# Gated cross-attention with seven-product projections and top-2 routed LoRA layer

A Trainium2 kernel in raw Bass, and a series of changes to it. Each change is traced through the code, then its result is given.

The kernel projects context tokens to values in four groups of seven block products (`M1` to `M7`), runs attention over sixteen head pairs, projects the result back, and adds a base layer plus top-2 routed low-rank experts. For the projections each fp32 operand is split into a high part by ScalarE and a low part by VectorE, and TensorE accumulates three passes in PSUM. VectorE and GpSimd form the sums of quarters in small buffers such as `sv` and `tt`, and VectorE adds product parts into `stage`, which SP's DMAs spill to `v_dram`. There is no automatic ordering: every engine has its own stream, and counting semaphores such as `sv_ok`, `wv_lo_ok`, `vd_ok` and `v_stored` order each write against its readers.

## The inputs

The reference program's inputs, by name, type and shape:

~~~text
x: float32 [8, 128, 512]
ctx_4096: float32 [8, 128, 512]
mask_BxSxS2_bk0: bool [8, 128, 128]
g_xattn: float32 [1]
g_ffn: float32 [1]
L0_xattn_position_bias: float32 [32, 128, 128]
L0_xattn_ln_weight: float32 [512]
L0_xattn_w_q: float32 [4096, 512]
L0_xattn_w_k: float32 [4096, 512]
L0_xattn_w_v: float32 [4096, 512]
L0_xattn_w_out: float32 [512, 4096]
L0_ffn_W_base: float32 [512, 512]
L0_ffn_b_base: float32 [512]
L0_ffn_W_router: float32 [8, 512]
L0_ffn_A: float32 [8, 16, 512]
L0_ffn_B: float32 [8, 512, 16]
~~~

## The kernel

This version passes the check below. Parts that the changes do not touch are left out, as marked.

~~~python
from contextlib import ExitStack
import concourse.bass as bass
from concourse import mybir
F32 = mybir.dt.float32
F32R = mybir.dt.float32r
BF16 = mybir.dt.bfloat16
U8 = mybir.dt.uint8
U32 = mybir.dt.uint32
ALU = mybir.AluOpType
ACT = mybir.ActivationFunctionType
AX = mybir.AxisListType
P = 128
B = 8
D = 512
DC = D // P
H = 32
HALF = B // 2
W = HALF * P
PAIRS = H // 2
STEPS = 4 * PAIRS
E = 8
R = 16
ER = E * R
LW = ER + E
EPS = 1e-5
SCALING = 32 / R
MASKED = 1e30
WARM_UP = 30
M1, M2, M3, M4, M5, M6, M7 = range(7)
VORD = (M1, M2, M5, M6, M7, M3, M4)
UORD = (M1, M2, M6, M5, M7, M3, M4)
NP = 7
GROUPS = 4
HT = ((0, 0), (1, 1), (0, 1), (1, 0))
STEP_OF = {ht: j for j, ht in enumerate(HT)}
SLOT_PRODUCTS = ((2, 2), (1, 2), (2, 2), (1, 2))
WRING = 4
VRING = 5
ORING = 4
EARLY = 5
EARLY_PAIRS = 3
LAST_PAIRS = 4
ROUTE_SHIFTED = 3
ROUTE_STEPS = 19
X_SPLITS = {(2, 1): (0,), (2, 2): (1,), (2, 3): (2,), (2, 4): (3,), (2, 5): (4,), (2, 6): (5,), (3, 0): (6,)}
def flamingo_block(nc, x, ctx_t, mask, gates, bias, ln_w, w_qk, w_v, w_o, w_base, w_lora, w_up, b_base, out):
    v_dram = nc.dram_tensor("v_spill", (PAIRS, 2, 2, P, HALF, P), F32, kind="Internal").ap()
    at_dram = nc.dram_tensor("at_spill", (PAIRS, P, 2, 2, W), F32, kind="Internal").ap()
    stack = ExitStack()
    with stack:
        def sb(name, shape, dt=F32, on=stack):
            return on.enter_context(nc.sbuf_tensor(name, shape, dt))
        def sem(name):
            return stack.enter_context(nc.semaphore(name))
        mask8 = sb("mask8", [P, B, P], U8)
        mneg = sb("mneg", [P, B, P], BF16)
        ident = sb("ident", [P, P])
        allowed = sb("allowed", [P, B])
        lnw = sb("lnw", [P, DC])
        gate = sb("gate", [P, 2])
        tg = sb("tg", [P, 2])
        half_pow = sb("half_pow", [P, 2, HALF])
        stats = sb("stats", [P, B, 6])
# ... lines 64 to 72 left out
        with first:
# ... lines 74 to 81 left out
            raw_v = sb("raw_v", [P, 2, 2, 2, W], on=first)
            wv = sb("wv", [P, 2, 2, 2, W], F32R, on=first)
            sv = sb("sv", [P, 2, 2, W], on=first)
            v_tmp = sb("v_tmp", [P, 2, HALF, W], on=first)
# ... lines 86 to 140 left out
        bank = [stack.enter_context(nc.psum_tensor(f"bank{n}", [P, W], F32)) for n in range(8)]
# ... lines 142 to 174 left out
        x1t_ps, x1t_hi_ok, x1t_lo_ok = sem("x1t_ps"), sem("x1t_hi_ok"), sem("x1t_lo_ok")
        lora_ps, route, lexp_ok, hw_ok = [sem(n) for n in ("lora_ps", "route", "lexp_ok", "hw_ok")]
        hwt_ps, hwt_hi_ok, hwt_lo_ok, y_ps, y_ok = [sem(n) for n in ("hwt_ps", "hwt_hi_ok", "hwt_lo_ok", "y_ps", "y_ok")]
        stored = sem("stored")
        ctx_raw = tok[:, :].rearrange("p (h c n) -> p h c n", h=2, c=DC)
        x_f = tok[:, :].rearrange("p (c n) -> p c n", c=DC)
        tt = [xs[:, 0:2, :], xs[:, 2:4, :]]
        def ctx_q(c, n):
            return ctx_raw[:, n, 2 * c:2 * c + 2, :]
        def x_q(c, n):
            return x_f[:, 2 * c:2 * c + 2, W * n:W * n + W]
        def token_source(quarter, m):
            return {M1: quarter(0, 0), M2: quarter(1, 0), M3: quarter(1, 1), M4: tt[1], M5: tt[0], M6: tt[1], M7: tt[0]}[m]
        def x_of(t):
            return x_raw[t // HALF][:, t % HALF, :]
        def by_chunk(weights):
            return weights.rearrange("p k (c n) -> p c k n", c=2)
        def by_pair(weights):
            return weights.rearrange("p c (k n) -> p c k n", k=2)
        def first_wv(c):
            return raw_v[:, 0, 0, :, 2 * P * c:2 * P * c + 2 * P]
        def first_split(n, c):
            return wv[:, 0, n, c, :].rearrange("p (k n) -> p k n", k=2)
        def raw_v_q(r, c):
            return raw_v[:, r, c, :, :]
        def wv_source(m):
            return {M1: raw_v_q(0, 0), M2: raw_v_q(0, 1), M3: sv[:, 1, :, :], M4: raw_v_q(1, 1),
                    M5: sv[:, 0, :, :], M6: sv[:, 1, :, :], M7: sv[:, 0, :, :]}[m]
        def raw_q(p, r, c):
            return raw[:, p % 2, r, :, c, :]
        def wq_source(p, m):
            return {M1: raw_q(p, 0, 0), M2: raw_q(p, 0, 1), M3: sq[:, 1, :, :], M4: raw_q(p, 1, 1),
                    M5: sq[:, 0, :, :], M6: sq[:, 1, :, :], M7: sq[:, 2, :, :]}[m]
        def cols(k):
            return slice(P * k, P * k + P)
        def v_evac(g, m, t):
            at = {M1: 0, M5: 1, M6: 2, M4: 3, M2: 0, M7: 1, M3: 2}[m]
            return (16 if m in (M1, M5, M6, M4) else 12) * g + 4 * at + t + 1
        def evac(p, m, w):
            at = {M1: 0, M6: 1, M5: 2, M4: 3, M2: 0, M7: 1, M3: 2}[m]
            return (8 if m in (M1, M5, M6, M4) else 6) * p + 2 * at + w + 1
        def unit_of(p, m):
            return NP * p + UORD.index(m)
        def three_passes(pe, dst, pairs, first=True, last=True):
            n, total = 0, 3 * len(pairs)
            for (l_hi, l_lo), (r_hi, r_lo) in pairs:
                for a, b in ((l_hi, r_hi), (l_hi, r_lo), (l_lo, r_hi)):
                    mm = pe.matmul(dst, a, b, start=first and n == 0, stop=last and n == total - 1, skip_group_check=True)
                    n += 1
            return mm
        STAGE_ORDER = (M2, M7, M3, M4)
        def stage_use(g, m):
            return 4 * g + STAGE_ORDER.index(m)
        def slot_products(s):
            if s < STEPS - 4:
                return SLOT_PRODUCTS[s % 4][0] + 1, SLOT_PRODUCTS[s % 4][1]
            return (1, 1) if s == STEPS - 4 else (0, 1)
        QUARTER = {M2: (0, 0), M7: (1, 1), M3: (0, 1), M4: (1, 0)}
        QSTEP = {m: STEP_OF[QUARTER[m]] for m in QUARTER}
        block = stack.enter_context(nc.Block())
        @block.sync
        def _(sp):
            def load_wv(g, r, c):
                own = w_v[4 * g + 2 * r:4 * g + 2 * r + 2, :, W * c:W * c + W]
                sp.dma_start(raw_v[:, r, c, :, :], own.rearrange("k p n -> p k n")).then_inc(wv_in[r][c], 16)
            def load_ctx(c, n):
                sp.dma_start(ctx_q(c, n), ctx_t[n, :, 2 * c:2 * c + 2, :]).then_inc(ctx_in[c, n], 16)
            for c, b_in, a_in in ((0, b11_in, a11_in), (1, ctx_in[0, 0], wv_in[0][0])):
                sp.dma_start(ctx_raw[:, 0, c, :], ctx_t[0, :, c, :]).then_inc(b_in, 16)
                sp.dma_start(first_wv(c), w_v[0:2, :, 2 * P * c:2 * P * c + 2 * P].rearrange("k p n -> p k n")).then_inc(a_in, 16)
            load_ctx(1, 0)
            load_wv(0, 0, 1)
            load_ctx(0, 1)
            load_wv(0, 1, 0)
            load_wv(0, 1, 1)
            load_ctx(1, 1)
            sp.dma_start(lnw[:, :], ln_w).then_inc(small_in, 16)
            sp.dma_start(gate[:, :], gates).then_inc(small_in, 16)
# ... lines 253 to 255 left out
            def store_v(g, m):
                r, n = QUARTER[m]
                for t in range(HALF):
                    if m == M4:
                        sp.wait_ge(va_ok, v_evac(g, m, t))
                    else:
                        sp.wait_ge(vd_ok, v_evac(g, m, t))
                    first_pair = 4 * g + 2 * r
                    dst = v_dram[first_pair:first_pair + 2, :, n, :, t, :].rearrange("q h p d -> p (q h) d")
                    sp.dma_start(dst, stage[:, t, :, :]).then_inc(v_stored[t], 16)
            def load_wq(p):
                for r in range(2):
                    sp.dma_start(raw[:, p % 2, r, :, :, :].rearrange("p w c n -> p (w c n)"),
                                 w_qk[2 * p + r, :, :]).then_inc(wq_in[p % 2][r], 16)
            def load_bias(p):
                sp.dma_start(bias_sb[:, p % 2, :, :], bias[p, :, :, :]).then_inc(bias_in[p % 2], 16)
            def load_v(s):
                h, n = HT[s % 4]
                sp.dma_start(v_sb[:, s % VRING, :, :], v_dram[s // 4, h, n, :, :, :]).then_inc(v_in[s % VRING], 16)
            for g in range(GROUPS):
                more = g + 1 < GROUPS
                store_v(g, M2)
                if more:
                    sp.wait_ge(sv_ok, 4 * g + 3)
                    sp.wait_ge(wv_lo_ok, NP * g + 1)
                    load_wv(g + 1, 0, 0)
                    load_wv(g + 1, 1, 0)
                else:
                    sp.wait_ge(xb_lo_ok, NP)
                    load_wq(0)
# ... lines 286 to 289 left out
                if more:
                    sp.wait_ge(sv_ok, 4 * g + 4)
                    sp.wait_ge(wv_lo_ok, NP * g + 2)
                    load_wv(g + 1, 0, 1)
                store_v(g, M3)
                if more:
                    sp.wait_ge(wv_lo_ok, NP * g + NP)
                    load_wv(g + 1, 1, 1)
                store_v(g, M4)
# ... lines 299 to 302 left out
            def load_o(q):
                for h in range(2):
                    if q:
                        sp.wait_ge(o_lo_ok, 4 * (q - 1) + 2 * h + 2)
                    sp.dma_start(raw_at[:, h, :], at_dram[q, :, h, :, :].rearrange("p t n -> p (t n)")).then_inc(o_in[h], 16)
                    sp.dma_start(raw_wo[:, h, :], w_o[q, :, D * h:D * h + D]).then_inc(o_in[h], 16)
            for p in range(PAIRS):
# ... lines 310 to 312 left out
                for j in range(4):
# ... lines 314 to 317 left out
                    if s + VRING < STEPS:
                        sp.wait_ge(a_ps, s + 1)
                        load_v(s + VRING)
                    if j == 2 and p + 2 < PAIRS:
                        sp.wait_ge(bm_ok, 4 * p + 4)
                        load_bias(p + 2)
# ... lines 324 to 326 left out
                    if (p, j) == (PAIRS - 2, 1):
                        load_o(1)
                    if (p, j) == (PAIRS - 2, 3):
                        load_o(2)
                    if (p, j) == (PAIRS - 1, 1):
                        load_o(3)
            for n in range(2):
                sp.wait_ge(at_stored[n], 16 * STEPS // 2)
            load_o(4)
            sp.dma_start(acc[:, :, :], x).then_inc(x2_in, 16)
            load_o(5)
            sp.dma_start(raw_base[:, :, :].rearrange("p c n -> p (c n)"), w_base).then_inc(base_in, 16)
            load_o(6)
            sp.dma_start(raw_lora[:, :, :].rearrange("p c n -> p (c n)"), w_lora).then_inc(lora_in, 16)
            sp.dma_start(raw_up[:, :], w_up).then_inc(up_in, 16)
            sp.dma_start(bb[:, :], b_base).then_inc(bb_in, 16)
            for q in range(7, PAIRS):
                load_o(q)
            for t in range(B):
                sp.wait_ge(y_ok, t + 1)
                sp.dma_start(out[:, t, :], acc[:, t, :]).then_inc(stored, 16)
            sp.wait_ge(stored, 16 * B)
        @block.gpsimd
        def _(pool):
            pool.memset(ident[:, :], 0.0).then_inc(ident_zero, 1)
            pool.wait_ge(ident_zero, 1)
            pool.affine_select(out=ident[:, :], in_=ident[:, :], compare_op=ALU.not_equal, fill=1.0,
                               base=0, pattern=[[-1, P]], channel_multiplier=1).then_inc(ident_ok, 1)
            for e in range(E):
                pool.memset(expert[:, e:e + 1], float(e)).then_inc(consts_ok, 1)
            pool.memset(half_pow[:, :, :], -0.5).then_inc(consts_ok, 1)
            steps = [0]
            def link(op):
                op.then_inc(pool_chain, 1)
                steps[0] += 1
                pool.wait_ge(pool_chain, steps[0])
            def token_sum(n, quarter, ok, lo_ok):
                if n == 1:
                    pool.tensor_tensor(tt[0], quarter(0, 1), quarter(0, 0), ALU.subtract).then_inc(ok, 1)
                if n == 2:
                    pool.wait_ge(ok, 1)
                    pool.tensor_tensor(tt[1], quarter(1, 1), tt[0], ALU.subtract).then_inc(ok, 1)
                if n == 3:
                    pool.wait_ge(ok, 2)
                    pool.wait_ge(lo_ok, VORD.index(M5) + 1)
                    pool.tensor_tensor(tt[0], quarter(1, 1), quarter(0, 1), ALU.subtract).then_inc(ok, 1)
                if n == 4:
                    pool.wait_ge(lo_ok, VORD.index(M6) + 1)
                    pool.tensor_tensor(tt[1], quarter(1, 0), tt[1], ALU.subtract).then_inc(ok, 1)
            def rms_scales(h):
                own = slice(HALF * h, HALF * h + HALF)
                pool.wait_ge(mv_ok, HALF * h + HALF)
                mean, var = mv[:, own, 0], mv[:, own, 1]
                link(pool.tensor_scalar(scales[:, 0, own], var, EPS, 0.0, ALU.add, ALU.add))
                link(pool.tensor_scalar(scales[:, 1, own], scales[:, 0, own], EPS, 0.0, ALU.mult, ALU.add))
                link(pool.tensor_tensor(scales[:, 1, own], scales[:, 1, own], var, ALU.add))
                link(pool.tensor_tensor(scales[:, :, own], scales[:, :, own], half_pow[:, :, :], ALU.pow))
                link(pool.tensor_tensor(shift[:, own], mean, scales[:, 1, own], ALU.mult))
                pool.tensor_scalar(shift[:, own], shift[:, own], -1.0, 0.0, ALU.mult, ALU.add).then_inc(scales_ok, 1)
            pool.wait_ge(ctx_in[1, 1], 16)
            token_sum(2, ctx_q, ct_ok, cb_lo_ok)
            token_sum(3, ctx_q, ct_ok, cb_lo_ok)
            pool.wait_ge(ctx_in[1, 0], 16)
            token_sum(4, ctx_q, ct_ok, cb_lo_ok)
            pool.wait_ge(consts_ok, E + 1)
            rms_scales(0)
            rms_scales(1)
            pool.wait_ge(mask_in, 16)
            pool.tensor_scalar(mneg[:, :, :], mask8[:, :, :], -1.0, MASKED, ALU.add, ALU.mult).then_inc(mneg_ok, 1)
            pool.wait_ge(tanh_ok, 1)
            link(pool.tensor_scalar(gated[:, 0, :], scales[:, 0, :], tg[:, 0:1], -1.0, ALU.mult, ALU.mult))
            link(pool.tensor_tensor(gated[:, 1, :], mv[:, :, 0], gated[:, 0, :], ALU.mult))
            pool.tensor_scalar(gated[:, 0, :], gated[:, 0, :], -1.0, 1.0, ALU.mult, ALU.add).then_inc(gs_ok, 1)
            pool.wait_ge(xf_ok, 2 * DC)
            pool.wait_ge(xr_used, B)
            token_sum(1, x_q, xt_ok, xb_lo_ok)
            token_sum(2, x_q, xt_ok, xb_lo_ok)
            token_sum(3, x_q, xt_ok, xb_lo_ok)
            token_sum(4, x_q, xt_ok, xb_lo_ok)
            def mask_step(s):
                p, j = s // 4, s % 4
                h, n = HT[j]
                if j == 0:
                    pool.wait_ge(bias_in[p % 2], 16 * (p // 2) + 16)
                if s:
                    pool.wait_ge(scored, s)
                else:
                    pool.wait_ge(mneg_ok, 1)
                head_bias = bias_sb[:, p % 2, h:h + 1, :].to_broadcast([P, HALF, P])
                pool.tensor_tensor(bm[:, :, :], head_bias, mneg[:, HALF * n:HALF * n + HALF, :], ALU.add).then_inc(bm_ok, 1)
            pool.wait_ge(wv_lo_ok, NP * GROUPS)
            mask_step(0)
            for p in range(PAIRS):
# ... lines 420 to 424 left out
            def rstd1(g):
                own = slice(2 * g, 2 * g + 2)
                pool.wait_ge(mv1_ok, 2 * g + 2)
                link(pool.tensor_scalar(scales[:, 0, own], mv[:, own, 1], EPS, 0.0, ALU.add, ALU.add))
                pool.tensor_tensor(scales[:, 0, own], scales[:, 0, own], half_pow[:, 0, 0:2], ALU.pow).then_inc(rstd1_ok, 1)
            def add_bias(g):
                for t in (2 * g, 2 * g + 1):
                    pool.wait_ge(x1n_ok, t + 1)
                    pool.tensor_tensor(acc[:, t, :], acc[:, t, :], bb[:, :], ALU.add).then_inc(x1b_ok, 1)
            pool.wait_ge(bg_ok, 1)
            for g in range(4):
# ... lines 436 to 438 left out
        def _(act):
            def token_hi(i, quarter, into, sums_ok, hi_ok, loaded=None):
                m = VORD[i]
                if m in (M1, M2, M3):
                    if loaded:
                        act.wait_ge(loaded[{M1: (0, 0), M2: (1, 0), M3: (1, 1)}[m]], 16)
                else:
                    act.wait_ge(sums_ok, {M5: 1, M6: 2, M7: 3, M4: 4}[m])
                act.activation(into[m][:, 0, :, :], token_source(quarter, m), ACT.Copy).then_inc(hi_ok, 1)
            def wv_hi(v):
                g, i = divmod(v, NP)
                m = VORD[i]
                if m in (M1, M2, M4):
                    r, c = {M1: (0, 0), M2: (0, 1), M4: (1, 1)}[m]
                    act.wait_ge(wv_in[r][c], 16 * g + 16)
                else:
                    act.wait_ge(sv_ok, 4 * g + {M5: 1, M6: 2, M7: 3, M3: 4}[m])
                if v >= 2:
                    act.wait_ge(v_prod, HALF * (v - 1))
                act.activation(by_pair(wv[:, v % 2, 0, :, :]), by_chunk(wv_source(m)), ACT.Copy).then_inc(wv_hi_ok, 1)
            def v_copies(v, tokens=range(HALF)):
                g, i = divmod(v, NP)
                m = VORD[i]
# ... lines 462 to 478 left out
            def scale_tokens(h):
                act.wait_ge(scales_ok, h + 1)
                for n in range(HALF):
                    t = HALF * h + n
                    act.activation((xs, xs1)[h][:, n, :], x_raw[h][:, n, :], ACT.Identity, bias=shift[:, t:t + 1],
                                   scale=scales[:, 1, t:t + 1]).then_inc(xr_ok, 1)
            def transposed_tokens(h):
                act.wait_ge(xr_used, HALF * h + HALF)
                if h == 0:
                    act.wait_ge(ct_ok, 4)
                for c in range(DC):
                    act.activation(x_f[:, c, W * h:W * h + W], ps_vd[c][:, :], ACT.Copy, scale=lnw[:, c:c + 1]).then_inc(xf_ok, 1)
            def wq_hi(u):
                p, i = divmod(u, NP)
                m = UORD[i]
                if m in (M1, M2, M4):
                    act.wait_ge(wq_in[p % 2][1 if m == M4 else 0], 16 * (p // 2) + 16)
                else:
                    act.wait_ge(sq_ok, 4 * p + {M5: 1, M6: 2, M7: 3, M3: 4}[m])
# ... lines 498 to 510 left out
            for v in range(NP * GROUPS):
# ... lines 512 to 527 left out
                if (g, i) == (0, NP - 1):
                    act.wait_ge(small_in, 32)
                    act.activation(tg[:, :], gate[:, :], ACT.Tanh).then_inc(tanh_ok, 1)
                if (g, i) == (1, 2):
                    act.wait_ge(cb_lo_ok, NP)
# ... lines 533 to 560 left out
            def softmax_exp(s):
                act.wait_ge(nmax_ok, s + 1)
                for k in range(HALF):
                    last = act.activation(pr[:, s % 2, cols(k)], pr[:, s % 2, cols(k)], ACT.Exp, bias=nmax[:, k:k + 1],
                                          accum_out=sums[:, k:k + 1])
                last.then_inc(exp_ok, 1)
# ... lines 567 to 581 left out
            def copy_attention(s):
                if s >= 0:
                    act.wait_ge(a_ps, s + 1)
                    if s >= 2:
                        act.wait_ge(at_stored[s % 2], 16 * (s // 2))
                    act.activation(at_sb[:, s % 2, :], ps_at[:, :], ACT.Copy).then_inc(at_ok, 1)
# ... lines 588 to 618 left out
            for q in range(ORING, PAIRS):
                o_hi(q)
                if q == 4:
                    act.wait_ge(x2_in, 16)
                    for t in range(B):
                        act.activation(acc[:, t, :], acc[:, t, :], ACT.Identity, bias=gated[:, 1, t:t + 1],
                                       scale=gated[:, 0, t:t + 1]).then_inc(acc_ok, 1)
                if q == 5:
# ... lines 627 to 633 left out
            def tokens1_hi(g):
                for t in (2 * g, 2 * g + 1):
                    act.wait_ge(x1t_ps, t + 1)
                    act.activation(x1_hi[:, t % HALF, :, :], ps_x1[t][:, :], ACT.Copy).then_inc(x1t_hi_ok, 1)
            def router_exp(g):
                act.wait_ge(route, ROUTE_STEPS * g + ROUTE_SHIFTED)
                act.activation(lg[:, :, :], lg[:, :, :], ACT.Exp).then_inc(lexp_ok, 1)
            def hwt_hi(g):
                act.wait_ge(hwt_ps, g + 1)
                if g:
                    act.wait_ge(y_ps, 2 * g)
                act.activation(hwt[:, :, 0, :], ps_lora[g][:, 0:2 * P], ACT.Copy).then_inc(hwt_hi_ok, 1)
# ... lines 646 to 656 left out
            hwt_hi(3)
        @block.vector
        def _(ve):
            def lo(dst, src, hi):
                return ve.tensor_tensor(dst, src, hi.bitcast(F32), ALU.subtract)
            def moments(batches, source, bn_sem, mv_sem):
                for t in batches:
                    ve.bn_stats(stats[:, t, :], source(t)).then_inc(bn_sem, 1)
                for t in batches:
                    ve.wait_ge(bn_sem, t + 1)
                    ve.bn_aggr(mv[:, t, :], stats[:, t, :]).then_inc(mv_sem, 1)
            def token_lo(i, quarter, into, hi_ok, lo_ok):
                m = VORD[i]
                ve.wait_ge(hi_ok, i + 1)
                lo(into[m][:, 1, :, :], token_source(quarter, m), into[m][:, 0, :, :]).then_inc(lo_ok, 1)
            def first_sums():
                ve.wait_ge(ctx_in[0, 1], 16)
                ve.tensor_tensor(tt[0], ctx_q(0, 1), ctx_q(0, 0), ALU.subtract).then_inc(ct_ok, 1)
                wv_sum(0, 1)
                wv_sum(0, 2)
            def wv_sum(g, n):
                if n == 1:
                    ve.wait_ge(wv_in[1][0], 16 * g + 16)
                    ve.wait_ge(wv_in[1][1], 16 * g + 16)
                    if g:
                        ve.wait_ge(wv_lo_ok, NP * (g - 1) + VORD.index(M7) + 1)
                    ve.tensor_tensor(sv[:, 0, :, :], raw_v_q(1, 0), raw_v_q(1, 1), ALU.add).then_inc(sv_ok, 1)
                if n == 2:
                    ve.wait_ge(wv_in[0][0], 16 * g + 16)
                    ve.wait_ge(sv_ok, 4 * g + 1)
                    if g:
                        ve.wait_ge(wv_lo_ok, NP * (g - 1) + VORD.index(M3) + 1)
                    ve.tensor_tensor(sv[:, 1, :, :], sv[:, 0, :, :], raw_v_q(0, 0), ALU.subtract).then_inc(sv_ok, 1)
                if n == 3:
                    ve.wait_ge(sv_ok, 4 * g + 2)
                    ve.wait_ge(wv_lo_ok, NP * g + VORD.index(M5) + 1)
                    ve.tensor_tensor(sv[:, 0, :, :], raw_v_q(0, 0), raw_v_q(1, 0), ALU.subtract).then_inc(sv_ok, 1)
                if n == 4:
                    ve.wait_ge(wv_in[0][1], 16 * g + 16)
                    ve.wait_ge(sv_ok, 4 * g + 2)
                    ve.wait_ge(wv_lo_ok, NP * g + VORD.index(M6) + 1)
                    ve.tensor_tensor(sv[:, 1, :, :], raw_v_q(0, 1), sv[:, 1, :, :], ALU.subtract).then_inc(sv_ok, 1)
            def wv_lo(v):
                ve.wait_ge(wv_hi_ok, v + 1)
                lo(by_pair(wv[:, v % 2, 1, :, :]), by_chunk(wv_source(VORD[v % NP])), by_pair(wv[:, v % 2, 0, :, :])).then_inc(wv_lo_ok, 1)
            def v_sums(v):
                g, i = divmod(v, NP)
                m = VORD[i]
                if m not in (M2, M7, M3):
                    return
                for t in range(HALF):
                    ve.wait_ge(v_prod, HALF * v + t + 1)
                    if stage_use(g, m):
                        ve.wait_ge(v_stored[t], 16 * stage_use(g, m))
                    dst = stage[:, t, :, :].rearrange("p h d -> p (h d)")
                    if m == M2:
                        ve.wait_ge(va_ok, v_evac(g, M1, t))
                        ve.tensor_tensor(dst, ps_vd[t][:, :], v_tmp[:, 0, t, :], ALU.add).then_inc(vd_ok, 1)
                    if m == M7:
                        ve.wait_ge(va_ok, v_evac(g, M5, t))
                        ve.tensor_tensor(dst, ps_va[t][:, :], v_tmp[:, 0, t, :], ALU.add).then_inc(vd_ok, 1)
                    if m == M3:
                        ve.wait_ge(va_ok, v_evac(g, M6, t))
                        ve.tensor_tensor(dst, ps_vd[t][:, :], v_tmp[:, 1, t, :], ALU.add).then_inc(vd_ok, 1)
            for c, hi_b, hi_a, n, lo_b, lo_a in ((0, early_hi_ok, early_hi_ok, 1, early_lo_ok, early_lo_ok),
                                                 (1, cb_hi_ok, wv_hi_ok, 0, cb_lo_ok, wv_lo_ok)):
                ve.wait_ge(hi_b, 1)
                lo(cb[M1][:, 1, c, :], ctx_raw[:, 0, c, :], cb[M1][:, 0, c, :]).then_inc(lo_b, 1)
                ve.wait_ge(hi_a, 1 + n)
                lo(first_split(1, c), first_wv(c), first_split(0, c)).then_inc(lo_a, 1)
            for v in range(NP * GROUPS):
                g, i = divmod(v, NP)
                if g == 0 and i + 1 < NP:
                    token_lo(i + 1, ctx_q, cb, cb_hi_ok, cb_lo_ok)
                if v + 1 < NP * GROUPS:
                    wv_lo(v + 1)
                if v == 0:
                    first_sums()
                if g and i < 2:
                    wv_sum(g, i + 1)
                v_sums(v)
                if i in (1, 2):
                    wv_sum(g, i + 2)
                if (g, i) == (0, NP - 1):
                    ve.wait_ge(x_in[0], 16)
                    moments(range(0, HALF), x_of, bn_ok, mv_ok)
                if (g, i) == (1, 1):
                    ve.wait_ge(x_in[1], 16)
                    moments(range(HALF, B), x_of, bn_ok, mv_ok)
                if (g, i) == (1, 0):
                    ve.wait_ge(mask_in, 16)
                    ve.tensor_reduce(allowed[:, :], mask8[:, :, :], AX.X, ALU.max).then_inc(allowed_ok, 1)
                for n in X_SPLITS.get((g, i), ()):
                    token_lo(n, x_q, xb, xb_hi_ok, xb_lo_ok)
            ve.wait_ge(allowed_ok, 1)
            def wq_sum(p, n):
                if n == 1:
                    ve.wait_ge(wq_in[p % 2][1], 16 * (p // 2) + 16)
                    if p:
                        ve.wait_ge(wq_lo_ok, unit_of(p - 1, M5) + 1)
                    ve.tensor_tensor(sq[:, 0, :, :], raw_q(p, 1, 0), raw_q(p, 1, 1), ALU.add).then_inc(sq_ok, 1)
                if n == 2:
                    ve.wait_ge(wq_in[p % 2][0], 16 * (p // 2) + 16)
# ... lines 760 to 771 left out
            def wq_lo(u):
                p, i = divmod(u, NP)
                ve.wait_ge(wq_hi_ok, u + 1)
                lo(wq[:, u % WRING, 1, :, :], wq_source(p, UORD[i]), wq[:, u % WRING, 0, :, :]).then_inc(wq_lo_ok, 1)
            def product_done(n):
# ... lines 777 to 784 left out
                if m == M2:
                    ve.wait_ge(ea_ok, evac(p, M1, w))
                    ve.tensor_tensor(dst[:, QSTEP[M2], :], ps_e[w][:, :], tmp[:, 0, w, :], ALU.add).then_inc(ed_ok, 1)
                if m == M7:
                    ve.wait_ge(ea_ok, evac(p, M5, w))
                    ve.tensor_tensor(dst[:, QSTEP[M7], :], ps_a[(2 * p + w) % 3][:, :], tmp[:, 0, w, :], ALU.add).then_inc(ed_ok, 1)
                if m == M3:
                    ve.wait_ge(ea_ok, evac(p, M6, w))
                    ve.tensor_tensor(dst[:, QSTEP[M3], :], ps_e[w][:, :], tmp[:, 1, w, :], ALU.add).then_inc(ed_ok, 1)
                if w == 1 and u + WRING < NP * PAIRS:
                    wq_lo(u + WRING)
            def scores(s):
                ve.wait_ge(s_ps, s + 1)
                ve.wait_ge(bm_ok, s + 1)
                if s >= 2:
                    ve.wait_ge(t_ps, s - 1)
                ve.tensor_tensor(pr[:, s % 2, :], ps_s[:, :], bm[:, :, :].rearrange("p b n -> p (b n)"), ALU.add).then_inc(scored, 1)
                ve.wait_ge(scored, s + 1)
                ve.tensor_reduce(nmax[:, :], pr[:, s % 2, :].rearrange("p (b k) -> p b k", b=HALF), AX.X, ALU.max,
                                 negate=True).then_inc(nmax_ok, 1)
            def probabilities(s):
                n = HT[s % 4][1]
                ve.wait_ge(exp_ok, s + 1)
                ve.reciprocal(rinv[:, :], sums[:, :]).then_inc(inv_ok, 1)
                ve.wait_ge(inv_ok, 2 * s + 1)
                ve.tensor_tensor(rinv[:, :], rinv[:, :], allowed[:, HALF * n:HALF * n + HALF], ALU.mult).then_inc(inv_ok, 1)
                ve.wait_ge(inv_ok, 2 * s + 2)
                own = pr[:, s % 2, :].rearrange("p (b k) -> p b k", b=HALF)
                ve.tensor_tensor(own, own, rinv[:, :].unsqueeze(2).to_broadcast([P, HALF, P]), ALU.mult).then_inc(pr_ok, 1)
            def o_lo(q):
                for h in range(2):
                    ve.wait_ge(o_hi_ok, 4 * q + 2 * h + 2)
                    lo(at_hl[q % ORING][:, 1, h, :], raw_at[:, h, :], at_hl[q % ORING][:, 0, h, :]).then_inc(o_lo_ok, 1)
                    lo(wo_hl[q % ORING][:, 1, h, :], raw_wo[:, h, :], wo_hl[q % ORING][:, 0, h, :]).then_inc(o_lo_ok, 1)
# ... lines 819 to 858 left out
            for q in range(ORING, PAIRS):
# ... lines 860 to 863 left out
                if q == 6:
# ... lines 865 to 868 left out
                    ve.wait_ge(bb_in, 16)
                    ve.tensor_scalar(bb[:, :], bb[:, :], tg[:, 1:2], None, ALU.mult).then_inc(bg_ok, 1)
            def add_output(t):
                ve.wait_ge(o_ps, t + 1)
                ve.wait_ge(acc_ok, t + 1)
                ve.scalar_tensor_tensor(acc[:, t, :], ps_o[t][:, :], tg[:, 0:1], acc[:, t, :], ALU.mult, ALU.add).then_inc(x1_ok, 1)
                ve.wait_ge(x1_ok, t + 1)
                moments((t,), lambda t: acc[:, t, :], bn1_ok, mv1_ok)
            def center(g):
                ve.wait_ge(rstd1_ok, g + 1)
                for t in (2 * g, 2 * g + 1):
                    if t >= 2:
                        ve.wait_ge(x1t_ps, t - 1)
                    ve.tensor_scalar(xn[:, t % 2, :], acc[:, t, :], mv[:, t, 0:1], scales[:, 0, t:t + 1],
                                     ALU.subtract, ALU.mult).then_inc(x1n_ok, 1)
            def tokens1_lo(g):
                for t in (2 * g, 2 * g + 1):
                    ve.wait_ge(x1t_hi_ok, t + 1)
                    lo(x1_lo[:, t % HALF, :, :], ps_x1[t][:, :].rearrange("p (c n) -> p c n", c=DC),
                       x1_hi[:, t % HALF, :, :]).then_inc(x1t_lo_ok, 1)
            steps = [0]
            def link(op, wait=True):
                op.then_inc(route, 1)
                steps[0] += 1
                if wait:
                    ve.wait_ge(route, steps[0])
            def spread(ap, n):
                return ap.unsqueeze(2).to_broadcast([P, 2, n])
            def routing(g):
# ... lines 898 to 903 left out
                ve.wait_ge(lexp_ok, g + 1)
                link(ve.tensor_reduce(lsum[:, :], lg[:, :, :], AX.X, ALU.add))
                link(ve.reciprocal(linv[:, :], lsum[:, :]))
                link(ve.tensor_tensor(lg[:, :, :], lg[:, :, :], spread(linv[:, :], E), ALU.mult))
                for k in range(2):
                    link(ve.max(top[:, k, :], lg[:, k, :]), wait=k == 1)
                for k in range(2):
                    link(ve.max_index(top_i[:, k, :], top[:, k, :], lg[:, k, :]), wait=k == 1)
                link(ve.tensor_copy(top_f[:, :, :], top_i[:, :, 0:2]), wait=False)
                link(ve.tensor_tensor(lsum[:, :], top[:, :, 0], top[:, :, 1], ALU.add))
                link(ve.reciprocal(linv[:, :], lsum[:, :]))
                link(ve.scalar_tensor_tensor(tw[:, :, :], top[:, :, 0:2], SCALING, spread(linv[:, :], 2), ALU.mult, ALU.mult))
                numbers = expert[:, :].unsqueeze(1).to_broadcast([P, 2, E])
                for n in range(2):
                    link(ve.tensor_tensor(hot[:, n, :, :], numbers, spread(top_f[:, :, n], E), ALU.is_equal), wait=n == 1)
                for n in range(2):
                    link(ve.tensor_tensor(hot[:, n, :, :], hot[:, n, :, :], spread(tw[:, :, n], E), ALU.mult), wait=n == 1)
                link(ve.tensor_tensor(comb[:, :, :], hot[:, 0, :, :], hot[:, 1, :, :], ALU.add))
                assert steps[0] == ROUTE_STEPS * (g + 1)
                if g:
                    ve.wait_ge(hwt_ps, g)
                weight = comb[:, :, :].unsqueeze(3).to_broadcast([P, 2, E, R])
                ve.tensor_tensor(hw[:, :, :].rearrange("p b (e r) -> p b e r", e=E),
                                 lora[:, :, 0:ER].rearrange("p b (e r) -> p b e r", e=E), weight, ALU.mult).then_inc(hw_ok, 1)
            def hwt_lo(g):
                ve.wait_ge(hwt_hi_ok, g + 1)
                lo(hwt[:, :, 1, :], ps_lora[g][:, 0:2 * P].rearrange("p (b n) -> p b n", b=2), hwt[:, :, 0, :]).then_inc(hwt_lo_ok, 1)
            def finish(g):
                for t in (2 * g, 2 * g + 1):
                    ve.wait_ge(y_ps, t + 1)
                    ve.wait_ge(x1b_ok, t + 1)
                    ve.scalar_tensor_tensor(acc[:, t, :], ps_x1[t][:, :], tg[:, 1:2], acc[:, t, :], ALU.mult, ALU.add).then_inc(y_ok, 1)
            ve.wait_ge(consts_ok, E + 1)
            add_output(0)
            add_output(1)
            center(0)
            add_output(2)
            tokens1_lo(0)
            add_output(3)
            center(1)
            add_output(4)
            routing(0)
            tokens1_lo(1)
            add_output(5)
            hwt_lo(0)
            center(2)
            finish(0)
            add_output(6)
            routing(1)
            tokens1_lo(2)
# ... lines 954 to 965 left out
        def _(pe):
# ... lines 967 to 969 left out
            def first_product():
                for c, b_ok, a_ok, n in ((0, early_lo_ok, early_lo_ok, 2), (1, cb_lo_ok, wv_lo_ok, 1)):
                    pe.wait_ge(b_ok, n)
                    pe.wait_ge(a_ok, n)
                    for t in range(HALF):
                        mm = three_passes(pe, ps_va[t][:, :], [((cb[M1][:, 0, c, cols(t)], cb[M1][:, 1, c, cols(t)]),
                                                                (wv[:, 0, 0, c, :], wv[:, 0, 1, c, :]))],
                                          first=c == 0, last=c == 1)
                        if c == 1:
                            mm.then_inc(v_prod, 1)
            def v_product(v, tokens=range(HALF)):
                g, i = divmod(v, NP)
                m = VORD[i]
                pe.wait_ge(wv_lo_ok, v + 1)
                if g == 0:
                    pe.wait_ge(cb_lo_ok, i + 1)
                for t in tokens:
                    if m == M1 and g:
                        pe.wait_ge(va_ok, v_evac(g - 1, M4, t))
                    if m == M2 and g:
                        pe.wait_ge(vd_ok, v_evac(g - 1, M3, t))
                        if g == 2:
# ... lines 992 to 1006 left out
            def token_transposes(h):
                if h == 0:
                    pe.wait_ge(vd_ok, v_evac(1, M3, HALF - 1))
                for n in range(HALF):
                    pe.wait_ge(xr_ok, HALF * h + n + 1)
                    for c in range(DC):
                        if h and n == 0:
                            pe.wait_ge(xf_ok, c + 1)
                        last = pe.transpose(ps_vd[c][:, cols(n)], (xs, xs1)[h][:, n, cols(c)], ident[:, :])
                    last.then_inc(xr_used, 1)
# ... lines 1017 to 1070 left out
            def transposes(s):
                if s:
                    pe.wait_ge(pt_ok, s)
                pe.wait_ge(pr_ok, s + 1)
                for k in range(HALF):
                    last = pe.transpose(ps_t[:, cols(k)], pr[:, s % 2, cols(k)], ident[:, :])
                last.then_inc(t_ps, 1)
            def attention(s):
                pe.wait_ge(pt_ok, s + 1)
                pe.wait_ge(v_in[s % VRING], 16 * (s // VRING) + 16)
                if s:
                    pe.wait_ge(at_ok, s)
                for k in range(HALF):
                    last = pe.matmul(ps_at[:, cols(k)], v_sb[:, s % VRING, k, :], pt_sb[:, cols(k)], start=True, stop=True)
                last.then_inc(a_ps, 1)
# ... lines 1086 to 1135 left out
            def last_outputs(b, pairs=LAST_PAIRS):
                for q in range(PAIRS - pairs, PAIRS):
                    mm = output(q, b)
                mm.then_inc(o_ps, 1)
            def x1_transposes(t):
# ... lines 1141 to 1143 left out
                if t in (4, 5):
                    pe.wait_ge(y_ok, t - 3)
                if t in (6, 7):
                    pe.wait_ge(x1_ok, t + 1)
# ... lines 1148 to 1150 left out
            def tokens1(t):
                return [(x1_hi[:, t % HALF, c, :], x1_lo[:, t % HALF, c, :]) for c in range(DC)]
            def lora(g):
                pe.wait_ge(ffn_lo_ok, 3)
                pe.wait_ge(x1_ok, 3 if g == 0 else 6)
                for t in (2 * g, 2 * g + 1):
                    pe.wait_ge(x1t_lo_ok, t + 1)
                    mm = three_passes(pe, ps_lora[g][:, LW * (t % 2):LW * (t % 2) + LW],
                                      [(tok1, (lora_hi[:, c, :], lora_lo[:, c, :])) for c, tok1 in enumerate(tokens1(t))])
                mm.then_inc(lora_ps, 1)
            def base(t, chunks=range(DC)):
                pe.wait_ge(x1t_lo_ok, t + 1)
                three_passes(pe, ps_x1[t][:, :], [(tokens1(t)[c], (base_hi[:, c, :], base_lo[:, c, :])) for c in chunks],
                             first=0 in chunks, last=False)
            def hw_transposes(g):
                pe.wait_ge(hw_ok, g + 1)
                for k in range(2):
                    last = pe.transpose(ps_lora[g][:, cols(k)], hw[:, k, :], ident[:, :])
                last.then_inc(hwt_ps, 1)
            def up(g):
                pe.wait_ge(hwt_lo_ok, g + 1)
                for t in (2 * g, 2 * g + 1):
                    three_passes(pe, ps_x1[t][:, :], [((hwt[:, t % 2, 0, :], hwt[:, t % 2, 1, :]), (up_hi[:, :], up_lo[:, :]))],
                                 first=False).then_inc(y_ps, 1)
# ... lines 1175 to 1219 left out
    def chunks(w, n):
        w = a(w)
        return w.reshape(-1, n, DC, P).transpose(0, 3, 2, 1).reshape(-1, P, DC * n)
# ... lines 1223 to 1238 left out
def kernel(**inputs):
# ... lines 1240 to 1244 left out
    for name, array in _layouts(**inputs).items():
        array = np.ascontiguousarray(array)
        arrays[f"in_{name}"] = array
        args[name] = nc.dram_tensor(f"in_{name}", array.shape, mybir.dt.from_np(array.dtype), kind="ExternalInput").ap()
    args["out"] = nc.dram_tensor("out_y", (P, B, D), F32, kind="ExternalOutput").ap()
# ... lines 1250 to 1253 left out
~~~

## The check

Each version is built for the chip and then run in the instruction-level simulator with its race detector on. The run must end, and the outputs must be finite and agree with the reference within bounds. A version can fail by a data race (a PSUM bank conflict among them), a semaphore race, a deadlock, NaN or inf, wrong values, a read of memory that it has not written, or a refusal by the build. The simulator fills memory that was never written with NaN and refuses most reads of bytes that still belong to an earlier tile.

## Change 1, to the kernel above

This one passes the check and is taken as given; some later changes start from it.

~~~diff
--- before.py
+++ after.py
@@ -40,6 +40,7 @@
 EARLY = 5
 EARLY_PAIRS = 3
 LAST_PAIRS = 4
+LAST_HALVES = (slice(0, D // 2), slice(D // 2, D))
 ROUTE_SHIFTED = 3
 ROUTE_STEPS = 19
 X_SPLITS = {(2, 1): (0,), (2, 2): (1,), (2, 3): (2,), (2, 4): (3,), (2, 5): (4,), (2, 6): (5,), (3, 0): (6,)}
@@ -342,10 +343,13 @@
             sp.dma_start(bb[:, :], b_base).then_inc(bb_in, 16)
             for q in range(7, PAIRS):
                 load_o(q)
-            for t in range(B):
+            for t in range(B - 1):
                 sp.wait_ge(y_ok, t + 1)
                 sp.dma_start(out[:, t, :], acc[:, t, :]).then_inc(stored, 16)
-            sp.wait_ge(stored, 16 * B)
+            for n, own in enumerate(LAST_HALVES):
+                sp.wait_ge(y_ok, B + n)
+                sp.dma_start(out[:, B - 1, own], acc[:, B - 1, own]).then_inc(stored, 16)
+            sp.wait_ge(stored, 16 * (B + 1))
         @block.gpsimd
         def _(pool):
             pool.memset(ident[:, :], 0.0).then_inc(ident_zero, 1)
@@ -672,8 +676,8 @@
             def first_sums():
                 ve.wait_ge(ctx_in[0, 1], 16)
                 ve.tensor_tensor(tt[0], ctx_q(0, 1), ctx_q(0, 0), ALU.subtract).then_inc(ct_ok, 1)
+                v_sums(1, (0,))
                 wv_sum(0, 1)
-                wv_sum(0, 2)
             def wv_sum(g, n):
                 if n == 1:
                     ve.wait_ge(wv_in[1][0], 16 * g + 16)
@@ -699,12 +703,12 @@
             def wv_lo(v):
                 ve.wait_ge(wv_hi_ok, v + 1)
                 lo(by_pair(wv[:, v % 2, 1, :, :]), by_chunk(wv_source(VORD[v % NP])), by_pair(wv[:, v % 2, 0, :, :])).then_inc(wv_lo_ok, 1)
-            def v_sums(v):
+            def v_sums(v, tokens=range(HALF)):
                 g, i = divmod(v, NP)
                 m = VORD[i]
                 if m not in (M2, M7, M3):
                     return
-                for t in range(HALF):
+                for t in tokens:
                     ve.wait_ge(v_prod, HALF * v + t + 1)
                     if stage_use(g, m):
                         ve.wait_ge(v_stored[t], 16 * stage_use(g, m))
@@ -732,9 +736,13 @@
                     wv_lo(v + 1)
                 if v == 0:
                     first_sums()
-                if g and i < 2:
+                if i < 2 and g:
                     wv_sum(g, i + 1)
-                v_sums(v)
+                if v == 1:
+                    v_sums(v, (1, 2, 3))
+                    wv_sum(0, 2)
+                else:
+                    v_sums(v)
                 if i in (1, 2):
                     wv_sum(g, i + 2)
                 if (g, i) == (0, NP - 1):
@@ -930,9 +938,11 @@
                 lo(hwt[:, :, 1, :], ps_lora[g][:, 0:2 * P].rearrange("p (b n) -> p b n", b=2), hwt[:, :, 0, :]).then_inc(hwt_lo_ok, 1)
             def finish(g):
                 for t in (2 * g, 2 * g + 1):
+                    ve.wait_ge(x1b_ok, t + 1)
                     ve.wait_ge(y_ps, t + 1)
-                    ve.wait_ge(x1b_ok, t + 1)
-                    ve.scalar_tensor_tensor(acc[:, t, :], ps_x1[t][:, :], tg[:, 1:2], acc[:, t, :], ALU.mult, ALU.add).then_inc(y_ok, 1)
+                    for own in LAST_HALVES if t == B - 1 else (slice(0, D),):
+                        ve.scalar_tensor_tensor(acc[:, t, own], ps_x1[t][:, own], tg[:, 1:2], acc[:, t, own],
+                                                ALU.mult, ALU.add).then_inc(y_ok, 1)
             ve.wait_ge(consts_ok, E + 1)
             add_output(0)
             add_output(1)
~~~

## Change 2, on top of change 1

This one passes the check and is taken as given; a later change starts from it.

~~~diff
--- before.py
+++ after.py
@@ -232,6 +232,9 @@
             return (1, 1) if s == STEPS - 4 else (0, 1)
         QUARTER = {M2: (0, 0), M7: (1, 1), M3: (0, 1), M4: (1, 0)}
         QSTEP = {m: STEP_OF[QUARTER[m]] for m in QUARTER}
+        tt_ok = sem("tt_ok")
+        xtest = wv[:, 1, 0, 0, 0:64].bitcast(BF16)
+        xsrc = wv[:, 0, 0, 0, 0:64].bitcast(BF16)
         block = stack.enter_context(nc.Block())
         @block.sync
         def _(sp):
@@ -676,7 +679,6 @@
             def first_sums():
                 ve.wait_ge(ctx_in[0, 1], 16)
                 ve.tensor_tensor(tt[0], ctx_q(0, 1), ctx_q(0, 0), ALU.subtract).then_inc(ct_ok, 1)
-                v_sums(1, (0,))
                 wv_sum(0, 1)
             def wv_sum(g, n):
                 if n == 1:
@@ -703,12 +705,12 @@
             def wv_lo(v):
                 ve.wait_ge(wv_hi_ok, v + 1)
                 lo(by_pair(wv[:, v % 2, 1, :, :]), by_chunk(wv_source(VORD[v % NP])), by_pair(wv[:, v % 2, 0, :, :])).then_inc(wv_lo_ok, 1)
-            def v_sums(v, tokens=range(HALF)):
+            def v_sums(v):
                 g, i = divmod(v, NP)
                 m = VORD[i]
                 if m not in (M2, M7, M3):
                     return
-                for t in tokens:
+                for t in range(HALF):
                     ve.wait_ge(v_prod, HALF * v + t + 1)
                     if stage_use(g, m):
                         ve.wait_ge(v_stored[t], 16 * stage_use(g, m))
@@ -736,13 +738,9 @@
                     wv_lo(v + 1)
                 if v == 0:
                     first_sums()
-                if i < 2 and g:
+                if i < 2 and v:
                     wv_sum(g, i + 1)
-                if v == 1:
-                    v_sums(v, (1, 2, 3))
-                    wv_sum(0, 2)
-                else:
-                    v_sums(v)
+                v_sums(v)
                 if i in (1, 2):
                     wv_sum(g, i + 2)
                 if (g, i) == (0, NP - 1):
~~~

## Change 3, on top of change 1

This one passes the check and is taken as given; a later change starts from it.

~~~diff
--- before.py
+++ after.py
@@ -388,6 +388,7 @@
                 link(pool.tensor_tensor(shift[:, own], mean, scales[:, 1, own], ALU.mult))
                 pool.tensor_scalar(shift[:, own], shift[:, own], -1.0, 0.0, ALU.mult, ALU.add).then_inc(scales_ok, 1)
             pool.wait_ge(ctx_in[1, 1], 16)
+            pool.wait_ge(wv_lo_ok, 3)
             token_sum(2, ctx_q, ct_ok, cb_lo_ok)
             token_sum(3, ctx_q, ct_ok, cb_lo_ok)
             pool.wait_ge(ctx_in[1, 0], 16)
~~~

## Change 4, to the kernel above

~~~diff
--- before.py
+++ after.py
@@ -231,6 +231,9 @@
             return (1, 1) if s == STEPS - 4 else (0, 1)
         QUARTER = {M2: (0, 0), M7: (1, 1), M3: (0, 1), M4: (1, 0)}
         QSTEP = {m: STEP_OF[QUARTER[m]] for m in QUARTER}
+        tt_ok = sem("tt_ok")
+        xtest = wv[:, 1, 0, 0, 0:64].bitcast(BF16)
+        xsrc = wv[:, 0, 0, 0, 0:64].bitcast(BF16)
         block = stack.enter_context(nc.Block())
         @block.sync
         def _(sp):
@@ -673,7 +676,6 @@
                 ve.wait_ge(ctx_in[0, 1], 16)
                 ve.tensor_tensor(tt[0], ctx_q(0, 1), ctx_q(0, 0), ALU.subtract).then_inc(ct_ok, 1)
                 wv_sum(0, 1)
-                wv_sum(0, 2)
             def wv_sum(g, n):
                 if n == 1:
                     ve.wait_ge(wv_in[1][0], 16 * g + 16)
~~~

The change removes `wv_sum(0, 2)` from `first_sums` and adds an unused semaphore `tt_ok` and two unused `wv` views. Two things are to be checked: whether the new `bitcast(BF16)` views of `wv` are accepted by the build, and whether some remaining call still computes group 0's second sum and raises `sv_ok` to the 2 that `wv_sum(0, 3)` and `wv_hi` wait for.

Each new view covers 64 four-byte elements of `wv`, 128 as BF16. No instruction reads or writes `xtest` or `xsrc`, and nothing waits on `tt_ok`, so these three lines put nothing into any engine's stream.

Of the weight sums, `first_sums` now issues only `wv_sum(0, 1)`, which takes `sv_ok` to 1. In the loop, `if g and i < 2:` is false throughout group 0, and `wv_sum(g, i + 2)` at i = 1 and 2 gives sums 3 and 4. No call computes group 0's sum 2.

At v = 1 VectorE reaches `wv_sum(0, 3)` and waits for `sv_ok` at 2. Every remaining increment of `sv_ok` is a VectorE instruction behind that wait, the first being this sum itself. ScalarE stops in `wv_hi` for M6 at `sv_ok` 2, and SP, after `store_v(0, M2)`, at `sv_ok` 3. VectorE's `token_lo(3)` and `wv_lo(3)` lie at v = 2, so GpSimd's `token_sum(4)` stays at `cb_lo_ok` 4 and TensorE's product 3 at `wv_lo_ok` 4. All wait on VectorE, which waits on itself: a deadlock.

Verdict: it deadlocks.

Result: the version deadlocked.

~~~text
DeadlockException: Deadlock detected!
simulate(): machine quiescent with 6 timeline(s) still parked — deadlock:
  Core 0: DVE waits for an instruction of its own.
  Core 0: DVE is stuck at I-2870 (EventSemaphore, just before kernel.py:695): sv_ok (Sem136) is 1 and must be >= 2. DVE I-2871 (TensorTensor, kernel.py:695) would add 1, but comes 1 instruction after this wait, on the same engine; 13 more instructions would add to it.
  Core 0: ACT is stuck at I-949 (EventSemaphore, just before kernel.py:461): sv_ok (Sem136) is 1 and must be >= 2. DVE I-2871 (TensorTensor, kernel.py:695) would add 1, but comes 1 instruction after I-2870, where DVE is stuck; 13 more instructions would add to it.
[cut]
~~~

## Change 5, on top of change 3

~~~diff
--- before.py
+++ after.py
@@ -677,8 +677,8 @@
             def first_sums():
                 ve.wait_ge(ctx_in[0, 1], 16)
                 ve.tensor_tensor(tt[0], ctx_q(0, 1), ctx_q(0, 0), ALU.subtract).then_inc(ct_ok, 1)
-                v_sums(1, (0,))
                 wv_sum(0, 1)
+                wv_sum(0, 2)
             def wv_sum(g, n):
                 if n == 1:
                     ve.wait_ge(wv_in[1][0], 16 * g + 16)
~~~

The change replaces the call `v_sums(1, (0,))` in `first_sums` with `wv_sum(0, 2)` after `wv_sum(0, 1)`, and leaves the `v == 1` branch of the loop as it was. Two things are to be checked: whether all four tokens of group 0's M2 product reach `stage` and are counted in `vd_ok`, and whether `sv_ok` rises once for each of group 0's four sums.

`first_sums` no longer adds token 0 of product 1, and at v = 1 the branch calls `v_sums(v, (1, 2, 3))`. Group 0's M2 therefore writes `stage[:, 1]`, `stage[:, 2]` and `stage[:, 3]`, and raises `vd_ok` three times where `v_evac` counts four. No earlier instruction writes `stage[:, 0]`, because M2 is the first use (`stage_use(0, M2)` = 0).

`store_v(0, M2)` on SP waits for token 0 at `v_evac(0, M2, 0)` = 1. Token 1's addition supplies that 1, so SP starts the DMA from `stage[:, 0, :, :]`, which was never written. On a chip those bytes would enter `v_dram` as token 0's values.

For `sv_ok`, `first_sums` raises it to 2, and the branch issues `wv_sum(0, 2)` a second time, so group 0 raises it five times. That second write of `sv[:, 1, :, :]` waits for `wv_in[0][0]` 16 and `sv_ok` 1 and is not ordered behind the first. It stands behind tokens 2 and 3 in VectorE's stream, while SP is released by token 1, so the unwritten read is met first.

Verdict: it reads memory that it has not written, or goes out of bounds.

Result: the version read memory that it had not written, or went out of bounds.

~~~text
RuntimeError: Attempt to read data for sbuf tensor stage (id: 35) accessed memory that's uninitialized
~~~

## Change 6, on top of change 2

~~~diff
--- before.py
+++ after.py
@@ -232,9 +232,6 @@
             return (1, 1) if s == STEPS - 4 else (0, 1)
         QUARTER = {M2: (0, 0), M7: (1, 1), M3: (0, 1), M4: (1, 0)}
         QSTEP = {m: STEP_OF[QUARTER[m]] for m in QUARTER}
-        tt_ok = sem("tt_ok")
-        xtest = wv[:, 1, 0, 0, 0:64].bitcast(BF16)
-        xsrc = wv[:, 0, 0, 0, 0:64].bitcast(BF16)
         block = stack.enter_context(nc.Block())
         @block.sync
         def _(sp):
@@ -738,7 +735,7 @@
                     wv_lo(v + 1)
                 if v == 0:
                     first_sums()
-                if i < 2 and v:
+                if g and i < 2:
                     wv_sum(g, i + 1)
                 v_sums(v)
                 if i in (1, 2):
~~~

The change deletes the unused `tt_ok`, `xtest` and `xsrc`, and sets the loop's condition for `wv_sum(g, i + 1)` to `g and i < 2`. Two things are to be checked: whether group 0's second sum is still issued somewhere, so that `sv_ok` reaches the counts its waiters need, and whether no remaining line refers to the deleted names.

In the version it starts from, `first_sums` holds no weight sum but `wv_sum(0, 1)`, and `wv_sum(0, 2)` is issued by `if i < 2 and v:` at v = 1. With `g and i < 2` the condition is false for all seven steps of group 0. The only other call, `wv_sum(g, i + 2)` at i = 1 and 2, yields sums 3 and 4. Group 0's sum 2 has no caller, and `sv_ok` stands at 1.

At v = 1, behind `v_sums(1)`, VectorE enters `wv_sum(0, 3)` and waits for `sv_ok` at `4 * g + 2` = 2. The next increment is that sum's own, behind its wait. ScalarE's `wv_hi` for M6 needs 2 as well, and SP needs 3 before `load_wv(1, 0, 0)`. `token_lo(3)` and `wv_lo(3)` are VectorE's work of v = 2, so `cb_lo_ok` and `wv_lo_ok` stay at 3. GpSimd's `token_sum(4)` and TensorE's product 3 each want 4.

The deleted `tt_ok`, `xtest` and `xsrc` occur in no remaining line. The build is untouched by them, and the run ends with every stream parked behind VectorE.

Verdict: it deadlocks.

Result: the version deadlocked.

~~~text
DeadlockException: Deadlock detected!
simulate(): machine quiescent with 6 timeline(s) still parked — deadlock:
  Core 0: DVE waits for an instruction of its own.
  Core 0: DVE is stuck at I-2872 (EventSemaphore, just before kernel.py:696): sv_ok (Sem136) is 1 and must be >= 2. DVE I-2873 (TensorTensor, kernel.py:696) would add 1, but comes 1 instruction after this wait, on the same engine; 13 more instructions would add to it.
  Core 0: ACT is stuck at I-951 (EventSemaphore, just before kernel.py:462): sv_ok (Sem136) is 1 and must be >= 2. DVE I-2873 (TensorTensor, kernel.py:696) would add 1, but comes 1 instruction after I-2872, where DVE is stuck; 13 more instructions would add to it.
[cut]
~~~
